# Layer norm, grouped-query attention and quantised gated MLP of a transformer block

A Trainium2 kernel in raw Bass for eight cores, and a series of changes to it. Each change is traced through the code, then its result is given.

The kernel normalises 2048 tokens, projects Q, K and V, runs attention in 32 units of 16 score steps, and fills tensor-engine gaps with Q and output projections. It adds the residual for eight 128-token tiles (0 to 3 in the W fill tiles, 4 to 7 in `x2_tile` and `tile7`), then normalises and transposes them into the four `B_` blocks, and forms the sums XS(1), XS(3), XS(4), XS(6) and XS(7). Sixty-four `gu_unit` calls each compute seven block products in place of eight, from weights that `center` shifts by -128 and `wsum` combines, and a down projection follows. The large SBUF tensors share one arena addressed in KB, and matmul results lie in four two-bank PSUM tensors, PS_A to PS_D. Each engine runs its own list in trace order, and only explicit waits on counting semaphores (PE, ACT, DVE, GP and others for DMAs) order one engine against another.

## The inputs

The reference program's inputs, by name, type and shape, before any split over the cores:

~~~text
L0_attn_x: float32 [4, 2048, 2048]
L0_attn_Wq: float32 [2048, 2048]
L0_attn_bq: float32 [2048]
L0_attn_Wk: float32 [2048, 512]
L0_attn_bk: float32 [512]
L0_attn_Wv: float32 [2048, 512]
L0_attn_bv: float32 [512]
L0_attn_Wo: float32 [2048, 2048]
L0_attn_bo: float32 [2048]
L0_ffn_gate_w: int32 [8192, 2048]
L0_ffn_gate_scale: float32 [8192]
L0_ffn_up_w: int32 [8192, 2048]
L0_ffn_up_scale: float32 [8192]
L0_ffn_down_w: int32 [2048, 8192]
L0_ffn_down_scale: float32 [2048]
~~~

## The kernel

This version passes the check below. Parts that the changes do not touch are left out, as marked.

~~~python
import numpy as np
import ml_dtypes
import concourse.bass as bass
import concourse.mybir as mybir
from concourse.bass_utils import run_bass_kernel_spmd
from contextlib import ExitStack
F32 = mybir.dt.float32
BF16 = mybir.dt.bfloat16
I32 = mybir.dt.int32
U8 = mybir.dt.uint8
AF = mybir.ActivationFunctionType
ALU = mybir.AluOpType
AX = mybir.AxisListType
P = 128
D = 2048
S = 2048
TOK = 1024
KVD = 512
NH, NKV, HD = 32, 8, 64
II = 8192
EPS = 1e-5
KB = 1024
ARENA_BYTES = 203 * KB
def _pair_of_head(h):
    j2, r = divmod(h, 8)
    if r < 4:
        return 4 * j2 + r, 0
    return 4 * j2 + (r - 4), 64
def _heads_of_pair(pj):
    j2, i = divmod(pj, 4)
    return 8 * j2 + i, 8 * j2 + 4 + i
def build_program():
    nc = bass.Bass("TRN2", target_bir_lowering=False)
    xt = nc.dram_tensor("xt", [S, D], F32, kind="ExternalInput")
    wq = nc.dram_tensor("wq", [16, P, D], F32, kind="ExternalInput")
    wk = nc.dram_tensor("wk", [P, II], F32, kind="ExternalInput")
    wv = nc.dram_tensor("wv", [P, II], F32, kind="ExternalInput")
    wo = nc.dram_tensor("wo", [4, P, II], F32, kind="ExternalInput")
    bq2 = nc.dram_tensor("bq2", [P, 16], F32, kind="ExternalInput")
    bk2 = nc.dram_tensor("bk2", [P, 4], F32, kind="ExternalInput")
    bvb = nc.dram_tensor("bvb", [P, KVD], F32, kind="ExternalInput")
    bob = nc.dram_tensor("bob", [P, D], F32, kind="ExternalInput")
    gwt = nc.dram_tensor("gwt", [32, P, 4096], I32, kind="ExternalInput")
    uwt = nc.dram_tensor("uwt", [32, P, 4096], I32, kind="ExternalInput")
    dwt = nc.dram_tensor("dwt", [4, 8, P, 4096], I32, kind="ExternalInput")
    gs2 = nc.dram_tensor("gs2", [P, 64], F32, kind="ExternalInput")
    us2 = nc.dram_tensor("us2", [P, 64], F32, kind="ExternalInput")
    dsb_d = nc.dram_tensor("dsb", [P, D], F32, kind="ExternalInput")
    ident_d = nc.dram_tensor("ident", [P, P], BF16, kind="ExternalInput")
    out_d = nc.dram_tensor("out", [TOK, D], F32, kind="ExternalOutput")
    x2d = nc.dram_tensor("x2d", [TOK, D], F32, kind="Internal")
    hmd = nc.dram_tensor("hmd", [12, P, D], BF16, kind="Internal")
    with ExitStack() as ctx:
        def sbuf(name, shape, dtype):
            return ctx.enter_context(nc.sbuf_tensor(name, shape, dtype))
        def psum(name, shape, dtype):
            return ctx.enter_context(nc.psum_tensor(name, shape, dtype))
# ... lines 58 to 60 left out
        def bfv(off, cols):
            return vb[:, off // 2: off // 2 + cols]
        def f32v(off, cols):
            return vf[:, off // 4: off // 4 + cols]
# ... lines 65 to 73 left out
        PS_A = psum("PS_A", [P, 1024], F32)
        PS_B = psum("PS_B", [P, 1024], F32)
        PS_C = psum("PS_C", [P, 1024], F32)
        PS_D = psum("PS_D", [P, 1024], F32)
        PS_TR = PS_D.bitcast(BF16)
        SEM = {}
        for _s in (["XDC", "XDI", "BOB", "WK", "WV"]
# ... lines 81 to 90 left out
            SEM[_s] = ctx.enter_context(nc.semaphore(_s))
        PE = SEM["PE"]
        ACT = SEM["ACT"]
        DVE = SEM["DVE"]
        GP = SEM["GP"]
        EL = {"t": [], "v": [], "s": [], "y": [], "g": []}
        C = dict(pe=0, act=0, dve=0, gp=0)
        DC = {k: 0 for k in SEM}
        def y_dma(sname, out, in_):
            s = SEM[sname]
            EL["y"].append(lambda e, o=out, i=in_:
                           e.dma_start(o, i).then_inc(s, 16))
            DC[sname] += 16
            return DC[sname]
        def g_dma(sname, out, in_):
            s = SEM[sname]
            EL["g"].append(lambda e, o=out, i=in_:
                           e.dma_start(o, i).then_inc(s, 16))
            DC[sname] += 16
            return DC[sname]
        def _wait(lst, sem, val):
            if val > 0:
                if isinstance(sem, str):
                    sem = SEM[sem]
                lst.append(lambda e, s=sem, v=val: e.wait_ge(s, v))
        def t_wait(sem, val):
            _wait(EL["t"], sem, val)
        def v_wait(sem, val):
            _wait(EL["v"], sem, val)
        def s_wait(sem, val):
            _wait(EL["s"], sem, val)
        def y_wait(sem, val):
            _wait(EL["y"], sem, val)
        def g_wait(sem, val):
            _wait(EL["g"], sem, val)
        def mm(out, l, r, start, stop, inc=False, skip=False):
            if inc:
                C['pe'] += 1
                EL["t"].append(lambda e, o=out, ll=l, rr=r, a=start, b=stop, k=skip:
                               e.matmul(o, ll, rr, start=a, stop=b,
                                        skip_group_check=k).then_inc(PE, 1))
            else:
                EL["t"].append(lambda e, o=out, ll=l, rr=r, a=start, b=stop, k=skip:
                               e.matmul(o, ll, rr, start=a, stop=b,
                                        skip_group_check=k))
            return C['pe']
        def t_trans(out, in_, inc=False):
            if inc:
                C['pe'] += 1
                EL["t"].append(lambda e, o=out, i=in_:
                               e.transpose(o, i, identb[:]).then_inc(PE, 1))
            else:
                EL["t"].append(lambda e, o=out, i=in_:
                               e.transpose(o, i, identb[:]))
            return C['pe']
# ... lines 146 to 158 left out
        def v_op(name, *args, inc=False, chain=False):
            if chain:
                v_wait(DVE, C['dve'])
            if inc:
                C['dve'] += 1
                EL["v"].append(lambda e, n=name, a=args:
                               getattr(e, n)(*a).then_inc(DVE, 1))
            else:
                EL["v"].append(lambda e, n=name, a=args: getattr(e, n)(*a))
            return C['dve']
        def g_op(name, *args):
            C['gp'] += 1
            EL["g"].append(lambda e, n=name, a=args:
                           getattr(e, n)(*a).then_inc(GP, 1))
            return C['gp']
        HT_KB = {0: 82, 1: 0, 2: 66, 3: 130}
        def HT(b, c):
            return bfv((HT_KB[b] + c) * KB, 512)
        def HT_all(b):
            return bfv(HT_KB[b] * KB, 16 * 512).rearrange("p (c n) -> p c n", c=16)
        def KT(j2):
            return bfv((16 + 4 * j2) * KB, 2048)
        def V128(t):
            return bfv((32 + 2 * t) * KB, 1024)
        def CTXT(qh, dc):
            return bfv((66 + 16 * qh + dc) * KB, 512)
        WK = bfv(98 * KB, II)
        WV = bfv(114 * KB, II)
        def WQ(i):
            return bfv((130 + 4 * (i % 4)) * KB, D)
        XT_KB = [146, 154, 170, 178]
        def XT(g):
            return f32v(XT_KB[g % 4] * KB, D)
        def HB(g):
            return bfv((186 + 4 * (g % 3)) * KB, D)
        def PT(n):
            return bfv((146 + 2 * (n % 8)) * KB, 1024)
        def QT(grp, i):
            return bfv((162 + 4 * (grp % 2) + i) * KB, 512)
        def CTU(u):
            return f32v((170 + 4 * (u % 2)) * KB, 1024)
        REC = f32v(178 * KB, 1024)
        BOB = f32v(182 * KB, D)
        def XC(w):
            return f32v((190 + 2 * (w % 4)) * KB, 512)
        def half(ps, i):
            return ps[:, (i % 2) * 512:(i % 2) * 512 + 512]
# ... lines 206 to 210 left out
        ORDER = [8, 9, 10, 11, 12, 13, 14, 15, 0, 1, 2, 3, 4, 5, 6, 7]
        xd_x, dve_mv, act_r, dve_n, pe_tr = {}, {}, {}, {}, {}
        ev0, ev1, pe_v, dve_v1, pe_k, act_k = {}, {}, {}, {}, {}, {}
        xd_consts = [0]
        def ld_x(g):
            y_wait(DVE, dve_n.get(g - 4, 0))
            xd_x[g] = ("XD%d" % (g % 4), y_dma(
                "XD%d" % (g % 4), XT(g), xt[ORDER[g] * P:(ORDER[g] + 1) * P, :]))
# ... lines 219 to 225 left out
        def rstd(k):
            s_wait(DVE, dve_mv[k])
            s_act(mv[k % 8][:, 2:3], mv[k % 8][:, 1:2], AF.Ln,
                  bias=epsb[:], inc=True)
            act_r[k] = s_act(mv[k % 8][:, 3:4], mv[k % 8][:, 2:3], AF.Exp,
                             scale=-0.5, inc=True, chain=True)
        def normalise(k, dst, src):
            v_wait(ACT, act_r[k])
            dve_n[k] = v_op("tensor_scalar", dst, src, mv[k % 8][:, 0:1],
                            mv[k % 8][:, 3:4], ALU.subtract, ALU.mult, inc=True)
        def stats1(g):
            v_wait(*xd_x[g])
            for c in range(4):
                v_op("bn_stats", bns[g % 8][:, c * 6:(c + 1) * 6],
                     XT(g)[:, c * 512:(c + 1) * 512], inc=True)
            dve_mv[g] = v_op("bn_aggr", mv[g % 8][:, 0:2], bns[g % 8][:],
                             inc=True, chain=True)
            rstd(g)
        def norm1(g):
            v_wait(PE, pe_tr.get((g - 3, 1), 0))
            normalise(g, HB(g), XT(g))
        def tr1(g):
            if g == 0:
                t_wait("XDI", xd_ident)
            t_wait(DVE, dve_n[g])
            for h in range(2):
                if g:
# ... lines 253 to 258 left out
        def trdst(g, h):
            b, bt = divmod(ORDER[g], 4)
            return (HT_all(b)[:, h * 8:(h + 1) * 8, bt * P:(bt + 1) * P],
                    PS_TR[:, h * 1024:(h + 1) * 1024]
                    .rearrange("p (c n) -> p c n", c=8))
        def trev(g):
            v_wait(PE, pe_tr[(g, 0)])
            ev0[g] = v_op("tensor_copy", *trdst(g, 0), inc=True)
            s_wait(PE, pe_tr[(g, 1)])
            ev1[g] = s_act(*trdst(g, 1), AF.Copy, inc=True)
        def vproj(g):
            b, bt = divmod(ORDER[g], 4)
            if g == 0:
                t_wait("WV", wd_wv)
            t_wait(DVE, max(ev0[g], dve_v1.get(g - 2, 0)))
            t_wait(ACT, ev1[g])
            for c in range(16):
                mm(half(PS_A, g), HT(b, c)[:, bt * P:(bt + 1) * P],
                   WV[:, c * 512:(c + 1) * 512], start=(c == 0), stop=(c == 15),
                   inc=(c == 15))
            pe_v[g] = C['pe']
        def vev(g):
            if g == 0:
                v_wait("XDC", xd_consts[0])
            v_wait(PE, pe_v[g])
            dve_v1[g] = v_op(
                "tensor_add",
                V128(ORDER[g]).rearrange("p (k n) -> p k n", k=8)[:, :, 0:64],
                half(PS_A, g).rearrange("p (k n) -> p k n", k=8),
                bvbb.rearrange("p (k n) -> p k n", k=8), inc=True)
        def kproj(i):
# ... lines 290 to 294 left out
            t_wait(DVE, ev0[g])
            t_wait(ACT, max(ev1[g], act_k.get(i - 2, 0)))
            for c in range(16):
                mm(half(PS_B, i), WK[:, c * 512 + m * P:c * 512 + (m + 1) * P],
                   HT(b, c), start=(c == 0), stop=(c == 15), inc=(c == 15))
            pe_k[i] = C['pe']
        def kev(i):
            b, m = ORDER[4 * (i // 4)] // 4, i % 4
            s_wait(PE, pe_k[i])
            act_k[i] = s_act(KT(m)[:, b * 512:(b + 1) * 512], half(PS_B, i),
                             AF.Identity, bias=bk2b[:, m:m + 1], inc=True)
        QLOC = [0, 2, 1, 3]
        wd_wq, pe_q, dve_q = {}, {}, {}
        def qmi(k):
            return 4 * ((k // 4) % 4) + QLOC[k % 4]
        def ld_wq(k):
            wd_wq[k] = ("WQ%d" % (k % 4),
                        g_dma("WQ%d" % (k % 4), WQ(k), wq[qmi(k), :, :]))
        def q_mm(k, c, ps):
            mm(ps, WQ(k)[:, c * P:(c + 1) * P], HT(k // 16, c),
               start=(c == 0), stop=(c == 15), inc=(c == 15))
            pe_q[k] = C['pe']
        def q_ev(k, ps):
            v_wait(PE, pe_q[k])
            for hh in range(2):
                pj, base = _pair_of_head(2 * qmi(k) + hh)
                dve_q[k] = v_op(
                    "tensor_scalar_add", QT(k // 4, pj % 4)[base:base + 64, :],
                    ps[hh * 64:(hh + 1) * 64, :],
                    bq2b[hh * 64:(hh + 1) * 64, qmi(k):qmi(k) + 1], inc=(hh == 1))
# ... lines 325 to 377 left out
        def ld_wo(i, n, kb):
            wd_wo[i] = ("WO%d" % (i % 4), g_dma("WO%d" % (i % 4),
                                                bfv(kb * KB, II), wo[n, :, :]))
        units = [(qh, pj) for qh in range(2) for pj in range(16)]
        act_e, pe_s, pe_x, dve_ct, dve_nm = {}, {}, {}, {}, {}
        XSCHED = {4: [0], 5: [1, 2], 6: [3], 7: [4, 5]}
        for s_ in range(8, 18):
            XSCHED[s_] = [s_ - 2]
        def scores(n):
# ... lines 387 to 391 left out
            if n == 0:
                t_wait(DVE, dve_0)
                t_wait(ACT, act_0)
            t_wait(ACT, act_e.get(n - 2, 0))
            if kc == 0 and i == 0 and grp:
                t_wait(DVE, dve_q[4 * grp + 3])
            mm(ps[:, 0:512], KT(j2)[0:64, kc * P:(kc + 1) * P],
# ... lines 399 to 406 left out
        def context(u, kc):
# ... lines 408 to 412 left out
            if kc == 0:
                t_wait(DVE, dve_ct.get(u - 1, 0))
            for hh in range(2):
                mm(PS_C[:, hh * 512:(hh + 1) * 512],
# ... lines 417 to 420 left out
        def divide(u):
            qh, pj = units[u]
            v_wait(PE, pe_x[16 * u + 15])
            v_wait(DVE, dve_nm.get(u - 2, 0))
            dve_ct[u] = v_op("tensor_copy", CTU(u), PS_C[:], inc=True)
            v_wait(DVE, max(dve_ct[u], dve_nm.get(u - 1, 0)))
            for hh in range(2):
                cs = slice(hh * 512, hh * 512 + 512)
                r = v_op("reciprocal", REC[0:64, cs], CTU(u)[64:128, cs], inc=True)
            for hh, h in enumerate(_heads_of_pair(pj)):
                cs = slice(hh * 512, hh * 512 + 512)
                b = (h % 2) * 64
                if hh == 0:
# ... lines 434 to 439 left out
        def fill_bank():
            k = fill_n[0]
            fill_n[0] += 1
            if k >= 2:
                t_wait(DVE, fill_free[k - 2])
            return k, half(PS_D, k)
# ... lines 446 to 461 left out
        def ld_xc(w):
            if w >= 4:
                y_wait("X2C%d" % (w % 4), xd_x2c[w - 4])
            n, tm = divmod(w, 4)
            xd_xc[w] = ("XC%d" % (w % 4), y_dma(
                "XC%d" % (w % 4), XC(w),
                xt[tm * P:(tm + 1) * P, n * 512:(n + 1) * 512]))
        def bo_xc(w):
            g_wait(*xd_xc[w])
            if w == 0:
                g_wait("BOB", xd_bob)
            n = w // 4
            gp_xc[w] = g_op("tensor_tensor", XC(w), XC(w),
                            BOB[:, n * 512:(n + 1) * 512], ALU.add)
        WO_KB = {0: 98, 1: 114, 2: 98, 3: 114}
# ... lines 477 to 479 left out
            bo_xc(w)
            t_wait(*wd_wo[n])
            t_wait(DVE, dve_nm[15])
            for dc in range(16):
                mm(ps, CTXT(0, dc)[:, tm * P:(tm + 1) * P],
                   bfv(WO_KB[n] * KB, II)[:, dc * 512:(dc + 1) * 512],
                   start=(dc == 0), stop=(dc == 15), inc=(dc == 15))
                if dc == 15:
                    pe_w[w] = C['pe']
                    v_wait(PE, pe_w[w])
                    v_wait(GP, gp_xc[w])
                    dve_w2[w] = v_op("tensor_tensor", XC(w), ps, XC(w), ALU.add,
                                     inc=True)
                    fill_free[f] = dve_w2[w]
                    v_wait(DVE, dve_w2[w])
                    dve_bn[w] = v_op("bn_stats", bns[tm][:, n * 6:(n + 1) * 6],
                                     XC(w), inc=True)
                    y_wait(DVE, dve_bn[w])
                    xd_x2c[w] = y_dma(
                        "X2C%d" % tm, x2d[tm * P:(tm + 1) * P,
                                          n * 512:(n + 1) * 512], XC(w))
                    if w + 4 < 16:
                        ld_xc(w + 4)
                    if w in (3, 7):
                        g_wait(PE, pe_w[w])
                        ld_wo(2 + w // 4, 2 + w // 4, WO_KB[2 + w // 4])
                yield
        def filler():
            for k in range(4, 20):
                yield from q_tile(k)
            k, w = 20, 0
            for pat in ("QQWQQWW", "QWQWQWQ", "QWQWQWQ", "WWWWWWW"):
                for c in pat:
                    if c == "Q":
                        yield from q_tile(k)
                        k += 1
                    else:
                        yield from w_tile(w)
                        w += 1
        F0 = [1, 1, 3, 2, 1, 0, 1, 0, 1, 1, 1, 1, 1, 1, 1, 0]
        F1 = [2, 1, 4, 4, 2, 0, 2, 0, 2, 2, 1, 2, 2, 1, 2, 1]
        FU0 = [0] * 8 + [2] * 8
        g_wait(PE, pe_0)
        ld_wo(0, 0, 98)
        ld_wo(1, 1, 114)
        fill = filler()
        for n in range(514):
            u, s = divmod(n, 16)
            if n < 512:
                scores(n)
            for uu, ss in ((u - 1, s + 16), (u, s)):
                if 0 <= uu < 32:
                    for kc in XSCHED.get(ss, ()):
                        context(uu, kc)
                        if kc == 15:
                            divide(uu)
            if n < 512:
                for _ in range((FU0 if u == 0 else F0 if u < 16 else F1)[s]):
                    next(fill)
            if n == 16 * 16:
                y_wait(PE, pe_0)
                for w in range(4):
                    ld_xc(w)
        for _ in fill:
            raise AssertionError
        def blk(kb, cols=512):
            return bfv(kb * KB, cols)
        SEQ = [0, 1, 4, 2, 5, 3, 6, 7]
        XR_KB = {0: 16, 1: 24, 4: 56, 2: 40, 5: 170, 3: 16, 6: 24, 7: 16}
        XR_PREV = {3: 0, 6: 1, 7: 3}
        def XR(tm):
            return f32v(XR_KB[tm] * KB, D)
        def HB2(tm):
            return bfv((198, 146)[SEQ.index(tm) % 2] * KB, D)
        XS_KB = {4: 32, 3: 40, 6: 48, 7: 56, 1: 150}
        def XS(j):
            return bfv(XS_KB[j] * KB, 4096)
        RAW_KB = [190, 98, 106, 114]
        def RAW(i):
            return bfv(RAW_KB[i % 4] * KB, 4096)
        SUM_KB = [158, 122]
        SUM_IDX = {5: 0, 1: 1, 2: 2, 7: 3, 6: 4}
        def SUM(i, j):
            return bfv((SUM_KB[i % 2] + 2 * SUM_IDX[j]) * KB, 1024)
        def WT(s):
            return f32v((132 + 4 * s) * KB, 512)
        def VT(s):
            return f32v((134 + 4 * s) * KB, 512)
        GS_IDX = {11: 0, 12: 1, 21: 2, 22: 3}
        def GSL(j):
            return bfv((140 + GS_IDX[j]) * KB, 512)
        PSALL = [PS_A, PS_B, PS_C, PS_D]
        def BK(i):
            return PSALL[i // 2][:, (i % 2) * 512:(i % 2) * 512 + 512]
        H2_KB = {(0, 0): 66, (1, 0): 74, (0, 1): 82, (1, 1): 90}
        def B_(hh, th):
            return bfv(H2_KB[(hh, th)] * KB, 4096).rearrange("p (c n) -> p c n", c=8)
        def xsv(j):
            return XS(j).rearrange("p (c n) -> p c n", c=8)
        hm_free = ([0 + 4 * i for i in range(8)] + [170 + 4 * i for i in range(5)])
        hm_home = {}
        for p_ in range(12):
            hm_home[p_] = [hm_free[p_] + b for b in range(4)]
        later = ([kb + b for kb in hm_free for b in range(4)]
                 + list(range(144, 150)) + [64, 65] + list(range(198, 203))
                 + list(range(74, 90)))
        late_first = later[48:] + later[:48]
        for p_ in range(12, 32):
            hm_home[p_] = late_first[4 * (p_ - 12):4 * (p_ - 12) + 4]
        reload_kb = [32 + 4 * i for i in range(8)] + [150 + 4 * i for i in range(4)]
        def HM(p, isub, th):
            return blk(hm_home[p][isub * 2 + th])
        raw_dma, pe_m, act_cen, dve_sum = {}, {}, {}, {}
        def load_raw(i):
            if i < 64:
                src = (gwt if i % 2 == 0 else uwt)[i // 2, :, :]
            else:
                src = dwt[(i - 64) // 8, DGRP[(i - 64) % 8], :, :]
            raw_dma[i] = ("RW%d" % (i % 4), g_dma("RW%d" % (i % 4), RAW(i), src))
        DGRP = [3, 4, 5, 6, 7, 0, 1, 2]
        def center(i, q):
            if q == 0:
                s_wait(*raw_dma[i])
            v = RAW(i)[:, q * 1024:(q + 1) * 1024]
            act_cen[i] = s_act(v, v, AF.Copy, bias=-128.0, inc=True)
        SUMS = {5: (0, 1, "add"), 1: (0, 3, "add"), 2: (2, 3, "add"),
                7: (1, 3, "subtract"), 6: (2, 0, "subtract")}
        def wsum(i, j):
            qa, qb, op = SUMS[j]
            v_wait(ACT, act_cen[i])
            v_wait(PE, pe_m.get((i - 2, j), 0))
            r = RAW(i)
            dve_sum[(i, j)] = v_op(
                "tensor_tensor", SUM(i, j), r[:, qa * 1024:(qa + 1) * 1024],
                r[:, qb * 1024:(qb + 1) * 1024], ALU_OF[op], inc=True)
        ALU_OF = {"add": ALU.add, "subtract": ALU.subtract}
        xd_xr, pe_wo, dve_x2, gp_xr, xd_x2o = {}, {}, {}, {}, {}
        pe_t2, act_t2, dve_xs = {}, {}, {}
        PS3 = [PS_A, PS_B, PS_C]
        WO2 = [bfv(kb * KB, II) for kb in (0, 130, 98, 114)]
        XRS = {16: 0, 24: 1, 56: 2, 40: 3, 170: 4}
        def n2(tm):
            return 16 + tm
        def ld_xr(tm):
            s = XRS[XR_KB[tm]]
            if tm == 0:
                y_wait(PE, pe_s[447])
            if tm == 1:
                y_wait(PE, pe_s[511])
            if tm in (4, 2):
                y_wait(PE, pe_x[511])
            if tm == 5:
                y_wait(DVE, dve_nm[31])
            if tm in XR_PREV:
                y_wait(DVE, dve_n[n2(XR_PREV[tm])])
            if tm < 4:
                y_wait("X2C%d" % tm, xd_x2c[12 + tm])
                src = x2d
            else:
                src = xt
            xd_xr[tm] = ("XR%d" % s, y_dma("XR%d" % s, XR(tm),
                                           src[tm * P:(tm + 1) * P, :]))
            if tm >= 4:
                g_wait(*xd_xr[tm])
                gp_xr[tm] = g_op("tensor_tensor", XR(tm), XR(tm), BOB, ALU.add)
        def wo_mm(tm, h, dcs):
            for dc in dcs:
                if tm == 4 and h == 0:
                    t_wait(DVE, dve_nm[31 if dc in (13, 15) else 30])
                for n in range(2):
                    mm(PS3[(2 * (tm - 4) + h) % 3][:, n * 512:n * 512 + 512],
                       CTXT(1, dc)[:, (tm - 4) * P:(tm - 3) * P],
                       WO2[2 * h + n][:, dc * 512:(dc + 1) * 512],
                       start=(dc == 0), stop=(dc == 15), inc=(dc == 15 and n == 1))
            pe_wo[(tm, h)] = C['pe']
        DC4 = [d for d in range(16) if d not in (13, 15)]
        def wo_tile(tm):
            if tm == 4:
                t_wait(ACT, act_e[511])
                t_wait(*wd_wo[4])
                t_wait(*wd_wo[5])
                wo_mm(4, 0, DC4)
                t_wait(*wd_wo[3])
                wo_mm(4, 1, DC4)
                wo_mm(4, 0, (13, 15))
                wo_mm(4, 1, (13, 15))
                return
            for h in range(2):
                idx = 2 * (tm - 4) + h
                t_wait(DVE, dve_ct[31] if idx == 2 else
                       dve_x2[(4 + (idx - 3) // 2, (idx - 3) % 2)])
                wo_mm(tm, h, range(16))
        def x2_tile(tm):
            for h in range(2):
                ps = PS3[(2 * (tm - 4) + h) % 3]
                v_wait(PE, pe_wo[(tm, h)])
                v_wait(GP, gp_xr[tm])
                sl = slice(h * 1024, h * 1024 + 1024)
                dve_x2[(tm, h)] = v_op("tensor_tensor", XR(tm)[:, sl], ps[:],
                                       XR(tm)[:, sl], ALU.add, inc=True)
                v_wait(DVE, dve_x2[(tm, h)])
                for c in (2 * h, 2 * h + 1):
                    bn = v_op("bn_stats", bns[tm][:, c * 6:(c + 1) * 6],
                              XR(tm)[:, c * 512:(c + 1) * 512], inc=True)
            y_wait(DVE, dve_x2[(tm, 1)])
            s = XRS[XR_KB[tm]]
            xd_x2o[tm] = y_dma("X2O%d" % s, x2d[tm * P:(tm + 1) * P, :], XR(tm))
            return bn
        def aggr2(tm, bn):
            v_wait(DVE, bn)
            dve_mv[n2(tm)] = v_op("bn_aggr", mv[tm][:, 0:2], bns[tm][:], inc=True)
            rstd(n2(tm))
        def norm2(tm):
            i = SEQ.index(tm)
            if tm < 4:
                v_wait(*xd_xr[tm])
            if i >= 2:
                v_wait(PE, pe_t2[(SEQ[i - 2], 1)])
            normalise(n2(tm), HB2(tm), XR(tm))
        def tr2(tm):
            i = SEQ.index(tm)
            t_wait(DVE, dve_n[n2(tm)])
            for h in range(2):
                if i:
                    t_wait(ACT, act_t2[(SEQ[i - 1], h)])
                else:
                    t_wait(DVE, max(fill_free.values()))
                for c in range(8):
                    c8 = h * 8 + c
                    t_trans(PS_TR[:, h * 1024 + c * P:h * 1024 + (c + 1) * P],
                            HB2(tm)[:, c8 * P:(c8 + 1) * P], inc=(c == 7))
                pe_t2[(tm, h)] = C['pe']
                s_wait(PE, pe_t2[(tm, h)])
                act_t2[(tm, h)] = s_act(
                    B_(h, tm // 4)[:, :, (tm % 4) * P:(tm % 4 + 1) * P],
                    PS_TR[:, h * 1024:(h + 1) * 1024]
                    .rearrange("p (c n) -> p c n", c=8), AF.Copy, inc=True)
        def xs_cols(tm):
            c = slice((tm - 4) * P, (tm - 3) * P)
            v_wait(ACT, act_t2[(tm, 1)] if tm < 7 else ev7["s"])
            if tm == 4:
                v_wait(DVE, dve_n[n2(4)])
                v_wait("X2O2", xd_x2o[4])
            for j, x, y, op in ((1, B_(0, 0), B_(1, 1), ALU.add),
                                (3, B_(0, 1), B_(1, 1), ALU.subtract),
                                (7, B_(1, 0), B_(1, 1), ALU.add),
                                (6, B_(0, 0), B_(0, 1), ALU.add)):
                dve_xs[j] = v_op("tensor_tensor", xsv(j)[:, :, c],
                                 x[:, :, c], y[:, :, c], op, inc=True)
        def tile7():
            for c in range(4):
                ps = PS3[(6 + c // 2) % 3][:, (c % 2) * 512:(c % 2) * 512 + 512]
                if c % 2 == 0:
                    t_wait(DVE, dve_x2[(5, 1) if c == 0 else (6, 0)])
                for dc in range(16):
                    mm(ps, CTXT(1, dc)[:, 384:512],
                       WO2[c][:, dc * 512:(dc + 1) * 512],
                       start=(dc == 0), stop=(dc == 15), inc=(dc == 15))
                v_wait(PE, C['pe'])
                v_wait(GP, gp_xr[7])
                v = XR(7)[:, c * 512:(c + 1) * 512]
                x2 = v_op("tensor_tensor", v, ps, v, ALU.add, inc=True)
                v_wait(DVE, x2)
                bn = v_op("bn_stats", bns[7][:, c * 6:(c + 1) * 6], v, inc=True)
                dve_x2[(7, c // 2)] = x2
                if c == 1:
                    xs4_cols(3)
                    wsum(0, 5)
                    tr2(6)
                if c == 2:
                    xs_cols(6)
            pe_wo[(7, 1)] = C['pe']
            aggr2(7, bn)
            wsum(0, 1)
            y_wait(DVE, x2)
            s_ = XRS[XR_KB[7]]
            xd_x2o[7] = y_dma("X2O%d" % s_, x2d[7 * P:8 * P, :], XR(7))
        def xs4_cols(tm):
            c = slice(tm * P, (tm + 1) * P)
            v_wait(ACT, act_t2[(tm, 1)])
            dve_xs[4] = v_op("tensor_tensor", xsv(4)[:, :, c],
                             B_(1, 0)[:, :, c], B_(0, 0)[:, :, c],
                             ALU.subtract, inc=True)
        def norm7():
            v_wait(ACT, act_r[n2(7)])
            v_wait(PE, pe_t2[(6 - 1, 1)])
            n = {}
            for h in (1, 0):
                sl = slice(h * 1024, h * 1024 + 1024)
                n[h] = v_op("tensor_scalar", HB2(7)[:, sl], XR(7)[:, sl],
                            mv[7][:, 0:1], mv[7][:, 3:4], ALU.subtract, ALU.mult,
                            inc=True)
            for h in (1, 0):
                t_wait(DVE, n[h])
                t_wait(ACT, act_t2[(6, h)])
                for c in range(8):
                    c8 = h * 8 + c
                    t_trans(PS_TR[:, h * 1024 + c * P:h * 1024 + (c + 1) * P],
                            HB2(7)[:, c8 * P:(c8 + 1) * P], inc=(c == 7))
                pe_t2[(7, h)] = C['pe']
                dst = B_(h, 1)[:, :, 384:512]
                src = PS_TR[:, h * 1024:(h + 1) * 1024] \
                    .rearrange("p (c n) -> p c n", c=8)
                if h == 1:
                    v_wait(PE, pe_t2[(7, h)])
                    ev7["v"] = v_op("tensor_copy", dst, src, inc=True)
                else:
                    s_wait(PE, pe_t2[(7, h)])
                    ev7["s"] = s_act(dst, src, AF.Copy, inc=True)
        ev7 = {}
        for tm in (0, 1, 4, 2, 5):
            ld_xr(tm)
        for tm in range(4):
            aggr2(tm, dve_bn[12 + tm])
        norm2(0)
        ld_xr(3)
        norm2(1)
        ld_xr(6)
        wo_tile(4)
        tr2(0)
        tr2(1)
        for i in range(4):
            g_wait("X2C%d" % i, xd_x2c[12 + i])
        g_wait(PE, pe_wo[(4, 1)])
        load_raw(0)
        aggr2(4, x2_tile(4))
        norm2(2)
        norm2(4)
        xs4_cols(0)
        xs4_cols(1)
        wo_tile(5)
        tr2(4)
        tr2(2)
        aggr2(5, x2_tile(5))
        norm2(3)
        ld_xr(7)
        norm2(5)
        xs_cols(4)
        xs4_cols(2)
        wo_tile(6)
        tr2(5)
        tr2(3)
        aggr2(6, x2_tile(6))
        xs_cols(5)
        norm2(6)
        for q in range(4):
            center(0, q)
        tile7()
        g_wait(PE, pe_wo[(7, 1)])
        for i in range(1, 4):
            load_raw(i)
        t_wait(ACT, act_cen[0])
        t_wait(DVE, dve_x2[(7, 0)])
        B11 = [blk(66 + c) for c in range(8)]
        B22 = [blk(90 + c) for c in range(8)]
        def xop(j):
            if j == 2:
                return B11
            if j == 5:
                return B22
            return [XS(j)[:, c * 512:(c + 1) * 512] for c in range(8)]
        def wop(u, j):
            if j == 3:
                src = RAW(u)[:, 0:1024]
            elif j == 4:
                src = RAW(u)[:, 3072:4096]
            else:
                src = SUM(u, j)
            return [src[:, c * P:(c + 1) * P] for c in range(8)]
        xops = {j: xop(j) for j in range(1, 8)}
        act_s5, act_g, dve_w, dve_v, dve_v2 = {}, {}, {}, {}, {}
        dve_t11, dve_t22, dve_hm = {}, {}, {}
        xd_hsp, xd_hrl = {}, {}
        def product(u, j, bank, first, last):
            w = wop(u, j)
            if u == 0 and j in dve_xs:
                t_wait(DVE, dve_xs[j])
            for c in range(8):
                mm(BK(bank), w[c], xops[j][c], start=(first and c == 0),
                   stop=(c == 7), inc=(c == 7), skip=not first)
            pe_m[(u, j)] = C['pe']
        def gu_unit(u):
            p, up = divmod(u, 2)
            ba, bd, be = 3 * up, 3 * up + 1, 3 * up + 2
            W, V = WT(up), VT(up)
            def sums(j):
                if u + 1 < 64:
                    wsum(u + 1, j)
            def cen(q):
                center(u + 2, q)
            def hmid(pos, isub, th, src, ready):
                v_wait(ACT, act_g[(p, pos)])
                if pos == 12 and p == 0:
                    for tm in (4, 5, 6, 7):
                        v_wait("X2O%d" % XRS[XR_KB[tm]], xd_x2o[tm])
                    v_wait(GP, gp_xr[7])
                if pos == 12 and p in hm_war:
                    v_wait("HSP", hm_war[p])
                dve_hm[(p, pos)] = v_op(
                    "scalar_tensor_tensor", HM(p, isub, th), src,
                    us2b[:, 2 * p + isub:2 * p + isub + 1], GSL(pos),
                    ALU.mult, ALU.mult, inc=True)
            def gate(pos, isub, src):
                if p > 0:
                    s_wait(DVE, dve_hm[(p - 1, pos)])
                act_g[(p, pos)] = s_act(
                    GSL(pos), src, AF.Silu,
                    scale=gs2b[:, 2 * p + isub:2 * p + isub + 1], inc=True)
            if u == 0:
                product(0, 4, bd, True, False)
                norm7()
                v_wait(DVE, ev7["v"])
                xs_cols(7)
                for j in (2, 7, 6):
                    wsum(0, j)
                t_wait(DVE, ev7["v"])
            t_wait(DVE, max(dve_sum[(u, 5)], dve_t22.get(u - 2, 0)))
            product(u, 5, be, True, False)
            s_wait(PE, pe_m[(u, 5)])
            if u >= 2:
                if up:
                    s_wait(DVE, dve_hm[(p - 1, 11)])
                else:
                    s_wait(DVE, dve_t11[u - 2])
            act_s5[u] = s_act(W, BK(be), AF.Copy, inc=True)
            if u == 0:
                for q in range(4):
                    center(1, q)
            t_wait(ACT, act_cen[u])
            t_wait(DVE, dve_v2.get(u - 2, 0))
            if u:
                product(u, 4, bd, True, False)
            v_wait(ACT, act_s5[u])
            v_wait(PE, pe_m[(u, 4)])
            dve_w[u] = v_op("tensor_tensor", W, BK(bd), W, ALU.subtract, inc=True)
            sums(5)
            cen(0)
            cen(1)
            t_wait(DVE, max(dve_sum[(u, 1)], dve_t11.get(u - 2, 0)))
            product(u, 1, ba, True, False)
            v_wait(PE, pe_m[(u, 1)])
            v_wait(DVE, dve_w[u])
            if u >= 2 and not up:
                v_wait(ACT, act_g[(p - 1, 22)])
            dve_v[u] = v_op("tensor_tensor", V, BK(ba), W, ALU.add, inc=True)
            sums(1)
            t_wait(ACT, act_s5[u])
            product(u, 3, be, False, False)
            if up:
                v_wait(PE, pe_m[(u, 3)])
                hmid(12, 0, 1, BK(be), None)
            else:
                s_wait(PE, pe_m[(u, 3)])
                gate(12, 0, BK(be))
            sums(2)
            cen(2)
            t_wait(DVE, max(dve_w[u], dve_sum[(u, 2)]))
            product(u, 2, bd, False, True)
            if up:
                v_wait(PE, pe_m[(u, 2)])
                hmid(21, 1, 0, BK(bd), None)
            else:
                s_wait(PE, pe_m[(u, 2)])
                gate(21, 1, BK(bd))
                v_wait(ACT, act_g[(p, 21)])
            v_wait(DVE, dve_v[u])
            dve_v2[u] = v_op("tensor_tensor", V, V, BK(bd), ALU.subtract, inc=True)
            sums(7)
            cen(3)
            t_wait(DVE, max(dve_v[u], dve_sum[(u, 7)]))
            product(u, 7, ba, False, True)
            v_wait(PE, pe_m[(u, 7)])
            dve_t11[u] = v_op("tensor_tensor", W, BK(ba), W, ALU.add, inc=True)
            sums(6)
            if up:
                v_wait(DVE, dve_t11[u])
                hmid(11, 0, 0, W, None)
            else:
                s_wait(DVE, dve_t11[u])
                gate(11, 0, W)
            t_wait(DVE, dve_sum[(u, 6)])
            if up:
                t_wait(DVE, dve_hm[(p, 12)])
            else:
                t_wait(ACT, act_g[(p, 12)])
            product(u, 6, be, False, True)
            v_wait(PE, pe_m[(u, 6)])
            v_wait(DVE, dve_v2[u])
            dve_t22[u] = v_op("tensor_tensor", V, V, BK(be), ALU.add, inc=True)
            if up:
                v_wait(DVE, dve_t22[u])
                hmid(22, 1, 1, V, None)
            else:
                s_wait(DVE, dve_t22[u])
                gate(22, 1, V)
            if u + 4 < 96:
                g_wait(PE, pe_m[(u, 3)])
                g_wait(DVE, dve_sum[(u, 6)])
                load_raw(u + 4)
            if up and p < 12:
                y_wait(DVE, dve_hm[(p, 22)])
                y_wait(DVE, dve_hm[(p, 11)])
                xd_hsp[p] = y_dma("HSP", hmd[p, :, :], blk(hm_home[p][0], 2048))
        hm_war = {}
        for p in range(32):
            if p == 12:
                for p_ in range(12, 32):
# ... lines 987 to 997 left out
        def X2P(tm):
            return f32v(((66 if tm < 4 else 82) + 2 * tm) * KB, 512)
        def TD(i):
            return f32v((132 + 2 * (i % 2)) * KB, 512)
# ... lines 1002 to 1013 left out
        for c in range(32):
# ... lines 1015 to 1017 left out
            t_wait(ACT, act_cen[i])
            if q == 0 and cc >= 5:
                t_wait("HRL%d" % (cc - 5), xd_hrl[cc - 5])
            if q == 0 and cc < 5:
                t_wait(DVE, dve_hm[(4 * grp + 3, 22)])
            for tm in range(8):
# ... lines 1024 to 1028 left out
                for k in range(8):
                    pr, isub = 4 * grp + k // 2, k % 2
                    mm(BK(tm), HM(pr, isub, tm // 4)[:, (tm % 4) * P:
                                                     (tm % 4 + 1) * P],
                       RAW(i)[:, k * 512:(k + 1) * 512],
                       start=(cc == 0 and k == 0), stop=(cc == 7 and k == 7),
                       inc=(k == 7))
                if cc == 7:
                    v_wait(PE, C['pe'])
                    if q == 0 and tm == 0:
                        v_wait("DSB", xd_dsb)
                    n = 8 * q + tm
# ... lines 1041 to 1055 left out
            if c + 2 < 32:
                for k in range(4):
                    center(i + 2, k)
            if cc == 7 and q < 3:
                for tm in range(8):
                    ld_x2(q + 1, tm)
# ... lines 1062 to 1067 left out
        def _(eng):
            for f in EL["t"]:
                f(eng)
        @block.vector
        def _(eng):
            for f in EL["v"]:
                f(eng)
        @block.scalar
        def _(eng):
            for f in EL["s"]:
                f(eng)
        @block.sync
        def _(eng):
            for f in EL["y"]:
                f(eng)
        @block.gpsimd
        def _(eng):
            for f in EL["g"]:
                f(eng)
    return nc
_cache = {}
def _get_program():
    if "p" not in _cache:
        _cache["p"] = build_program()
    return _cache["p"]
# ... lines 1093 to 1140 left out
def kernel(**inputs):
    nc = _get_program()
    in_maps = make_in_maps(inputs)
    res = run_bass_kernel_spmd(nc, in_maps, core_ids=list(range(8)))
    out = np.empty((4, S, D), np.float32)
    for c in range(8):
        b, half = divmod(c, 2)
        out[b, half * TOK:(half + 1) * TOK] = res.results[c]["out"]
    return out
~~~

## The check

Each version is built for the chip and then run in the instruction-level simulator with its race detector on. The run must end, and the outputs must be finite and agree with the reference within bounds. A version can fail by a data race (a PSUM bank conflict among them), a semaphore race, a deadlock, NaN or inf, wrong values, a read of memory that it has not written, or a refusal by the build. The simulator fills memory that was never written with NaN and refuses most reads of bytes that still belong to an earlier tile.

## Change 1, to the kernel above

~~~diff
--- before.py
+++ after.py
@@ -545,7 +545,7 @@
         def blk(kb, cols=512):
             return bfv(kb * KB, cols)
         SEQ = [0, 1, 4, 2, 5, 3, 6, 7]
-        XR_KB = {0: 16, 1: 24, 4: 56, 2: 40, 5: 170, 3: 16, 6: 24, 7: 16}
+        XR_KB = {0: 16, 1: 24, 4: 32, 2: 40, 5: 170, 3: 16, 6: 24, 7: 16}
         XR_PREV = {3: 0, 6: 1, 7: 3}
         def XR(tm):
             return f32v(XR_KB[tm] * KB, D)
@@ -617,7 +617,7 @@
         pe_t2, act_t2, dve_xs = {}, {}, {}
         PS3 = [PS_A, PS_B, PS_C]
         WO2 = [bfv(kb * KB, II) for kb in (0, 130, 98, 114)]
-        XRS = {16: 0, 24: 1, 56: 2, 40: 3, 170: 4}
+        XRS = {16: 0, 24: 1, 32: 2, 40: 3, 170: 4}
         def n2(tm):
             return 16 + tm
         def ld_xr(tm):
@@ -717,9 +717,6 @@
         def xs_cols(tm):
             c = slice((tm - 4) * P, (tm - 3) * P)
             v_wait(ACT, act_t2[(tm, 1)] if tm < 7 else ev7["s"])
-            if tm == 4:
-                v_wait(DVE, dve_n[n2(4)])
-                v_wait("X2O2", xd_x2o[4])
             for j, x, y, op in ((1, B_(0, 0), B_(1, 1), ALU.add),
                                 (3, B_(0, 1), B_(1, 1), ALU.subtract),
                                 (7, B_(1, 0), B_(1, 1), ALU.add),
@@ -741,24 +738,18 @@
                 x2 = v_op("tensor_tensor", v, ps, v, ALU.add, inc=True)
                 v_wait(DVE, x2)
                 bn = v_op("bn_stats", bns[7][:, c * 6:(c + 1) * 6], v, inc=True)
-                dve_x2[(7, c // 2)] = x2
                 if c == 1:
-                    xs4_cols(3)
-                    wsum(0, 5)
-                    tr2(6)
-                if c == 2:
-                    xs_cols(6)
+                    fill_gap()
             pe_wo[(7, 1)] = C['pe']
+            dve_x2[(7, 1)] = x2
             aggr2(7, bn)
-            wsum(0, 1)
             y_wait(DVE, x2)
             s_ = XRS[XR_KB[7]]
             xd_x2o[7] = y_dma("X2O%d" % s_, x2d[7 * P:8 * P, :], XR(7))
-        def xs4_cols(tm):
-            c = slice(tm * P, (tm + 1) * P)
-            v_wait(ACT, act_t2[(tm, 1)])
-            dve_xs[4] = v_op("tensor_tensor", xsv(4)[:, :, c],
-                             B_(1, 0)[:, :, c], B_(0, 0)[:, :, c],
+        def fill_gap():
+            xs_cols(5)
+            v_wait(ACT, act_t2[(3, 1)])
+            dve_xs[4] = v_op("tensor_tensor", xsv(4), B_(1, 0), B_(0, 0),
                              ALU.subtract, inc=True)
         def norm7():
             v_wait(ACT, act_r[n2(7)])
@@ -805,8 +796,6 @@
         aggr2(4, x2_tile(4))
         norm2(2)
         norm2(4)
-        xs4_cols(0)
-        xs4_cols(1)
         wo_tile(5)
         tr2(4)
         tr2(2)
@@ -815,21 +804,20 @@
         ld_xr(7)
         norm2(5)
         xs_cols(4)
-        xs4_cols(2)
         wo_tile(6)
         tr2(5)
         tr2(3)
         aggr2(6, x2_tile(6))
-        xs_cols(5)
         norm2(6)
         for q in range(4):
             center(0, q)
         tile7()
+        tr2(6)
         g_wait(PE, pe_wo[(7, 1)])
         for i in range(1, 4):
             load_raw(i)
         t_wait(ACT, act_cen[0])
-        t_wait(DVE, dve_x2[(7, 0)])
+        t_wait(DVE, max(dve_xs[4], dve_x2[(6, 1)]))
         B11 = [blk(66 + c) for c in range(8)]
         B22 = [blk(90 + c) for c in range(8)]
         def xop(j):
@@ -852,8 +840,6 @@
         xd_hsp, xd_hrl = {}, {}
         def product(u, j, bank, first, last):
             w = wop(u, j)
-            if u == 0 and j in dve_xs:
-                t_wait(DVE, dve_xs[j])
             for c in range(8):
                 mm(BK(bank), w[c], xops[j][c], start=(first and c == 0),
                    stop=(c == 7), inc=(c == 7), skip=not first)
@@ -888,9 +874,10 @@
             if u == 0:
                 product(0, 4, bd, True, False)
                 norm7()
+                xs_cols(6)
                 v_wait(DVE, ev7["v"])
                 xs_cols(7)
-                for j in (2, 7, 6):
+                for j in (5, 1, 2, 7, 6):
                     wsum(0, j)
                 t_wait(DVE, ev7["v"])
             t_wait(DVE, max(dve_sum[(u, 5)], dve_t22.get(u - 2, 0)))
@@ -915,7 +902,7 @@
             sums(5)
             cen(0)
             cen(1)
-            t_wait(DVE, max(dve_sum[(u, 1)], dve_t11.get(u - 2, 0)))
+            t_wait(DVE, max(dve_sum[(u, 1)], dve_t11.get(u - 2, 0), dve_xs[1]))
             product(u, 1, ba, True, False)
             v_wait(PE, pe_m[(u, 1)])
             v_wait(DVE, dve_w[u])
~~~

The change moves XR(4) onto XS(4)'s 32 KB slot, computes XS(4) in one pass inside tile7, shifts several xs_cols, wsum and tr2 calls later, and replaces per-product waits with two. Two things are to be checked: whether the X2O2 store has finished reading XR(4) before fill_gap writes XS(4), and whether the remaining DVE waits order every first-unit product after its XS writes.

`XR_KB` now puts XR(4) at 32 KB, the bytes of XS(4). Its store is queued on the sync queue in `x2_tile(4)`; `ld_xr(7)` is queued there later, after `norm2(3)`. Both transfers span 128 partitions, so both use all 16 DMA engines. The Trainium skill, under "DMA: Bandwidth & Descriptors", states that within one engine's queue a completed later descriptor means an earlier one has finished reading. The gpsimd addition behind `gp_xr[7]` awaits that load, and tile7 executes `v_wait(GP, gp_xr[7])` at c == 0, before `fill_gap()` at c == 1. The store has finished reading. `v_wait(DVE, x2)` likewise puts norm2(4)'s read in the past.

Product 4 waits for `max(dve_xs[4], dve_x2[(6, 1)])`, where fill_gap's tick is the larger and lies past the c == 1 read of PS_A. `wsum(0, 5)` is now traced after `xs_cols(6)` and `xs_cols(7)`, so `dve_sum[(u, 5)]` is a later tick than every write to XS(1), XS(3), XS(7) and XS(6). The tensor engine awaits it before product 5, and products 1, 3, 2, 7 and 6 stand behind that wait.

Verdict: it passes the check.

Result: the version passed the check.

## Change 2, on top of change 1

~~~diff
--- before.py
+++ after.py
@@ -840,6 +840,8 @@
         xd_hsp, xd_hrl = {}, {}
         def product(u, j, bank, first, last):
             w = wop(u, j)
+            if u == 0 and j in dve_xs:
+                t_wait(DVE, dve_xs[j])
             for c in range(8):
                 mm(BK(bank), w[c], xops[j][c], start=(first and c == 0),
                    stop=(c == 7), inc=(c == 7), skip=not first)
~~~

The change puts back, for the first unit only, a tensor-engine wait on dve_xs[j] before each product whose moving operand is an XS(j) buffer. Two things are to be checked: whether each dve_xs[j] read at trace time is the tick of the last write to XS(j), and whether the vector engine can reach that tick without needing a product queued behind the wait.

In the version it starts from, XS(4) has one write, in `fill_gap`, and `product(0, 4, bd, True, False)` is traced after tile7, so it takes that write's tick. The other four buffers are written by `xs_cols(4)`, `xs_cols(5)`, `xs_cols(6)` and `xs_cols(7)` in that trace order. Products 1, 3, 7 and 6 of unit 0 are traced after `xs_cols(7)`, so each reads the tick of columns 384:512, the last write. Keys 2 and 5 are not in `dve_xs`, so those products gain no wait.

For product 4, fill_gap needs `act_t2[(5, 1)]` and `act_t2[(3, 1)]`, whose transposes precede tile7 on the tensor queue. For the rest, `xs_cols(7)` needs `ev7["s"]`, which needs the transposes that `norm7` queues behind product 4 and ahead of product 5. Those need `n[h]` and tile 6's copies, and `tr2(6)` is queued before product 4. No tick depends on a product behind its own wait. `dve_sum[(0, 5)]`, awaited before product 5, is already later than all four.

Verdict: it passes the check.

Result: the version passed the check.

## Change 3, to the kernel above

~~~diff
--- before.py
+++ after.py
@@ -741,7 +741,6 @@
                 x2 = v_op("tensor_tensor", v, ps, v, ALU.add, inc=True)
                 v_wait(DVE, x2)
                 bn = v_op("bn_stats", bns[7][:, c * 6:(c + 1) * 6], v, inc=True)
-                dve_x2[(7, c // 2)] = x2
                 if c == 1:
                     xs4_cols(3)
                     wsum(0, 5)
@@ -749,6 +748,7 @@
                 if c == 2:
                     xs_cols(6)
             pe_wo[(7, 1)] = C['pe']
+            dve_x2[(7, 1)] = x2
             aggr2(7, bn)
             wsum(0, 1)
             y_wait(DVE, x2)
@@ -829,7 +829,7 @@
         for i in range(1, 4):
             load_raw(i)
         t_wait(ACT, act_cen[0])
-        t_wait(DVE, dve_x2[(7, 0)])
+        t_wait(DVE, max(dve_xs[4], dve_x2[(6, 1)]))
         B11 = [blk(66 + c) for c in range(8)]
         B22 = [blk(90 + c) for c in range(8)]
         def xop(j):
@@ -852,8 +852,6 @@
         xd_hsp, xd_hrl = {}, {}
         def product(u, j, bank, first, last):
             w = wop(u, j)
-            if u == 0 and j in dve_xs:
-                t_wait(DVE, dve_xs[j])
             for c in range(8):
                 mm(BK(bank), w[c], xops[j][c], start=(first and c == 0),
                    stop=(c == 7), inc=(c == 7), skip=not first)
@@ -915,7 +913,7 @@
             sums(5)
             cen(0)
             cen(1)
-            t_wait(DVE, max(dve_sum[(u, 1)], dve_t11.get(u - 2, 0)))
+            t_wait(DVE, max(dve_sum[(u, 1)], dve_t11.get(u - 2, 0), dve_xs[1]))
             product(u, 1, ba, True, False)
             v_wait(PE, pe_m[(u, 1)])
             v_wait(DVE, dve_w[u])
~~~

The change drops the first unit's per-product dve_xs[j] waits, adds dve_xs[1] to product 1's wait, and replaces the dve_x2[(7, 0)] wait before the units. Two things are to be checked: whether max(dve_xs[4], dve_x2[(6, 1)]) still covers tile7's reads of PS_A before product 4 writes there, and whether product 3 is ordered after the last write to XS(3).

In tile7, c == 0 and c == 1 use PS_A, and c == 2 and c == 3 use PS_B. Product 4 writes BK(1), the second half of PS_A. `xs4_cols(3)` is traced at c == 1 after that iteration's addition and `bn_stats`, so `dve_xs[4]` is two ticks past the last read of PS_A. The replacement still covers it.

XS(3) receives its last columns, 384:512, from `xs_cols(7)`, whose loop writes j = 1, 3, 7, 6 in that order. The tick of j = 3 is therefore `dve_xs[1]` plus one. Before product 1 the tensor engine waits for `max(dve_sum[(u, 1)], dve_t11.get(u - 2, 0), dve_xs[1])`. `wsum(0, 1)` was traced in tile7, so the maximum is `dve_xs[1]`. Before product 3 stands only `t_wait(ACT, act_s5[u])`, a scalar copy that waited for product 5 alone.

The next DVE wait, on `max(dve_w[u], dve_sum[(u, 2)])`, comes after product 3. Its matmuls can read XS(3) while the vector engine is still one write short of completing it.

Verdict: it fails with a data race.

Result: the version failed with a data race.

~~~text
RaceCondition: Single-core race (core 0)
READ(arena) without proper synchronization with prior op WRITE(arena) which is DVE instruction #449, but this READ is only synchronized with DVE instructions through #448.
Prior Instruction I-12450 : DVE TensorTensor out=[dt.bfloat16@arena_set+20864:[[103936, 128], [512, 8], [1, 128]]] in=[dt.bfloat16@arena_set+42368:[[103936, 128], [512, 8], [1, 128]], dt.bfloat16@arena_set+46464:[[103936, 128], [512, 8], [1, 128]]] op=AluOpType.subtract  update:S[DVE]++1
Current Instruction I-5380 :  PE Matmult out=[dt.float32@PS_B_set:[[1024, 128], [1, 512]]] in=[dt.bfloat16@arena_set+20480:[[103936, 128], [1, 512]], dt.bfloat16@arena_set+97280:[[103936, 128], [1, 128]]] start_tensor_calc=False stop_tensor_calc=False tile_size=(128, 128) tile_position=(0, 0) 
~~~

## Change 4, to the kernel above

This one passes the check and is taken as given; a later change starts from it.

~~~diff
--- before.py
+++ after.py
@@ -915,7 +915,7 @@
             sums(5)
             cen(0)
             cen(1)
-            t_wait(DVE, max(dve_sum[(u, 1)], dve_t11.get(u - 2, 0)))
+            t_wait(DVE, max(dve_sum[(u, 1)], dve_t11.get(u - 2, 0), dve_xs[1]))
             product(u, 1, ba, True, False)
             v_wait(PE, pe_m[(u, 1)])
             v_wait(DVE, dve_w[u])
~~~

## Change 5, on top of change 1

~~~diff
--- before.py
+++ after.py
@@ -808,6 +808,7 @@
         tr2(5)
         tr2(3)
         aggr2(6, x2_tile(6))
+        xs_cols(5)
         norm2(6)
         for q in range(4):
             center(0, q)
~~~

The change adds a call of xs_cols(5) between aggr2(6) and norm2(6), while fill_gap in tile7 still makes the same call. Two things are to be checked: whether the earlier call finds its B_ columns complete and its XS destinations free of live data, and whether the second call's writes to those columns are ordered after the first and before any product reads them.

The added call waits for `act_t2[(5, 1)]`. `tr2(5)` is traced just above it, and tile 1's columns were copied earlier on the scalar engine, so columns 128:256 of all four `B_` blocks are complete. It writes XS(1) at 150 KB, XS(3) at 40, XS(6) at 48 and XS(7) at 56. XR(2) held 40–48 KB, but tile 5's transposes waited for `dve_n[n2(5)]`, a tick after norm2(2). XR(4) lies at 32 KB, outside all four. `tr2(5)` waits on nothing that the call produces, so the vector engine is not blocked.

The second call is in `fill_gap`, at c == 1 of tile7, directly after `v_wait(DVE, x2)` and `bn_stats`. `x2` is a later tick than the four added writes, so the rewrite begins after they have finished, and it stores the same values from unchanged columns. Of the XS buffers product 4 reads only XS(4). Products 1, 3, 7 and 6 stand behind product 5's wait for `dve_sum[(0, 5)]`, traced after `xs_cols(7)` and so after both calls.

Verdict: it passes the check.

Result: the version passed the check.

## Change 6, to the kernel above

~~~diff
--- before.py
+++ after.py
@@ -829,7 +829,7 @@
         for i in range(1, 4):
             load_raw(i)
         t_wait(ACT, act_cen[0])
-        t_wait(DVE, dve_x2[(7, 0)])
+        t_wait(DVE, max(dve_xs[4], dve_x2[(6, 1)]))
         B11 = [blk(66 + c) for c in range(8)]
         B22 = [blk(90 + c) for c in range(8)]
         def xop(j):
~~~

The change replaces the tensor engine's wait on dve_x2[(7, 0)] before the first unit with a wait on the larger of dve_xs[4] and dve_x2[(6, 1)]. Two things are to be checked: whether that tick comes no earlier than tile7's last read of PS_A, whose bank product 4 overwrites, and whether the vector engine reaches it without waiting for later tensor work.

In tile7, `PS3[(6 + c // 2) % 3]` is PS_A for c == 0 and 1, and PS_B for c == 2 and 3. `product(0, 4, bd, True, False)` writes BK(1), the second half of PS_A, which the c == 1 addition reads last. That addition's tick is `dve_x2[(7, 0)]`. After it, `bn_stats` takes the next tick and `xs4_cols(3)` the one after, which becomes `dve_xs[4]`. `dve_x2[(6, 1)]` dates from `x2_tile(6)`, before tile7. The maximum is `dve_xs[4]`, two ticks past the old threshold, so every read of PS_A is covered.

To reach that tick the vector engine needs the c == 0 and c == 1 matmuls through `v_wait(PE, C['pe'])`, `gp_xr[7]`, and `act_t2[(3, 1)]`. The matmuls are queued ahead of the new wait, the gpsimd addition waits for the load of XR(7), and `tr2(3)` is traced before tile7. Nothing on that path is queued on the tensor engine after the wait. Product 4 itself also waits for this same `dve_xs[4]`.

Verdict: it passes the check.

Result: the version passed the check.

## Change 7, on top of change 4

~~~diff
--- before.py
+++ after.py
@@ -741,7 +741,6 @@
                 x2 = v_op("tensor_tensor", v, ps, v, ALU.add, inc=True)
                 v_wait(DVE, x2)
                 bn = v_op("bn_stats", bns[7][:, c * 6:(c + 1) * 6], v, inc=True)
-                dve_x2[(7, c // 2)] = x2
                 if c == 1:
                     xs4_cols(3)
                     wsum(0, 5)
@@ -749,6 +748,7 @@
                 if c == 2:
                     xs_cols(6)
             pe_wo[(7, 1)] = C['pe']
+            dve_x2[(7, 1)] = x2
             aggr2(7, bn)
             wsum(0, 1)
             y_wait(DVE, x2)
@@ -829,7 +829,7 @@
         for i in range(1, 4):
             load_raw(i)
         t_wait(ACT, act_cen[0])
-        t_wait(DVE, dve_x2[(7, 0)])
+        t_wait(DVE, max(dve_xs[4], dve_x2[(6, 1)]))
         B11 = [blk(66 + c) for c in range(8)]
         B22 = [blk(90 + c) for c in range(8)]
         def xop(j):
~~~

The change records only dve_x2[(7, 1)], after tile7's loop, and makes the tensor engine wait for max(dve_xs[4], dve_x2[(6, 1)]) instead of dve_x2[(7, 0)]. Two things are to be checked: whether no remaining reader needs the dve_x2[(7, 0)] entry, and whether the new tick covers tile7's reads of PS_A before product 4 writes BK(1).

`wo_tile` computes idx 2 to 5 for tiles 5 and 6. Index 2 takes `dve_ct[31]`, and 3, 4 and 5 take keys (4, 0), (4, 1) and (5, 0). tile7 reads (5, 1) and (6, 0). The wait before the units was the printed reader of (7, 0), and it now reads (6, 1), which `x2_tile(6)` has set. The single assignment after the loop stores the c == 3 tick under (7, 1), the value the loop left there before.

c == 0 and c == 1 place their results in PS_A, so BK(1), its second half, is last read by the c == 1 addition. `bn_stats` and then `xs4_cols(3)` follow in that iteration, and `dve_xs[4]` is the addition's tick plus two. That exceeds `dve_x2[(6, 1)]`, so the tensor engine passes only after both PS_A reads. `xs4_cols(3)` waits for `act_t2[(3, 1)]`, produced from `tr2(3)` before tile7, so the tick is reachable. Each product of unit 0 that reads an XS buffer keeps its own `dve_xs[j]` wait for the XS writes.

Verdict: it passes the check.

Result: the version passed the check.

## Change 8, to the kernel above

~~~diff
--- before.py
+++ after.py
@@ -717,9 +717,6 @@
         def xs_cols(tm):
             c = slice((tm - 4) * P, (tm - 3) * P)
             v_wait(ACT, act_t2[(tm, 1)] if tm < 7 else ev7["s"])
-            if tm == 4:
-                v_wait(DVE, dve_n[n2(4)])
-                v_wait("X2O2", xd_x2o[4])
             for j, x, y, op in ((1, B_(0, 0), B_(1, 1), ALU.add),
                                 (3, B_(0, 1), B_(1, 1), ALU.subtract),
                                 (7, B_(1, 0), B_(1, 1), ALU.add),
~~~

The change removes the two waits that xs_cols makes for tm == 4, one on dve_n[n2(4)] and one on X2O2. Two things are to be checked: whether norm2(4)'s read of XR(4) is still ordered before the write to XS(7) in the same bytes, and whether the X2O2 store of XR(4) has completed before that write.

XR(4) and XS(7) both occupy 56–64 KB. norm2(4) reads XR(4) and takes tick `dve_n[n2(4)]`. `tr2(4)` makes the tensor engine wait for that tick, and the scalar copy `act_t2[(4, 1)]` waits for those transposes. `xs_cols(4)` keeps `v_wait(ACT, act_t2[(tm, 1)] if tm < 7 else ev7["s"])`, so the vector read is ordered before the write.

The other reader is the store queued in `x2_tile(4)`, which reads XR(4) from the DMA engines and signals X2O2 by 16. It starts after `dve_x2[(4, 1)]`, and neither norm2(4) nor tr2(4) depends on its end. In this phase the vector engine's remaining DMA-backed waits ahead of `xs_cols(4)` are for XR(0) to XR(3) and, through gpsimd, XR(4) and XR(5). All those loads are queued on sync before the store, so their completion says nothing about it. `ld_xr(7)` is queued after the store, but `v_wait(GP, gp_xr[7])` comes only in tile7.

The j == 7 addition can therefore write the first columns of XS(7) while the store is still reading those bytes, putting sums of transposed activations into x2d.

Verdict: it fails with a data race.

Result: the version failed with a data race.

~~~text
RaceCondition: Single-core race (core 0)
WRITE(arena) without proper synchronization with prior op READ(arena) that updates X2O2 to 16, but this WRITE only waited on X2O2 >= 0. The prior op is SDMA packets on HWDGE queue of SP (qSPDynamicHW) engines 0,1,2,3,4,5,6,7,8,9,10,11,12,13,14,15 (#62 on engine 0).
Prior Instruction I-17254 :  SP DMACopy out=[dt.float32@x2d_set+1048576:[[2048, 128], [1, 2048]]] in=[dt.float32@arena_set+14336:[[51968, 128], [1, 2048]]] queue=qSPDynamicHW mode=Copy oob_is_err=True cce_op=AluOpType.bypass single_packet=False ant_dge_precooked=True  update:S[X2O2]+=16
[cut]
~~~

## Change 9, on top of change 6

~~~diff
--- before.py
+++ after.py
@@ -825,6 +825,7 @@
         for q in range(4):
             center(0, q)
         tile7()
+        tr2(6)
         g_wait(PE, pe_wo[(7, 1)])
         for i in range(1, 4):
             load_raw(i)
~~~

The change adds a call of tr2(6) after tile7, which already makes that call inside its loop. Two things are to be checked: whether the second call's transposes into PS_TR wait for the scalar engine's copies out of the first, and whether its copies into the B_ columns are ordered against xs_cols(6), which reads those columns on the vector engine.

Each `tr2(6)` call waits, for half h, on `t_wait(ACT, act_t2[(SEQ[i - 1], h)])`. `SEQ.index(6)` is 6, so the key is tile 3, in both calls. The first call transposes into PS_TR, which is PS_D, and queues scalar copies out of it. Between the calls the tensor queue holds the c == 2 and c == 3 matmuls and the old `t_wait(DVE, dve_x2[(6, 0)])`. The second call repeats the wait on `dve_n[n2(6)]`, which reaches back through `act_r[n2(6)]` to tile 6's rstd. The four `center(0, q)` operations follow that on the scalar engine, and only then the first call's copies. Nothing makes the tensor engine wait for them.

The second place does hold: `rstd` of tile 7 makes the scalar engine wait for `dve_mv[n2(7)]`, a vector tick after `xs_cols(6)`, ahead of the second copies.

The break is in PS_D. The second call's h == 0 transposes write the bank that the first call's h == 0 copy reads, on the same partitions. The Trainium skill's page "PSUM — Partial Sum Buffer" says the hardware does not arbitrate such accesses and raises an error.

Verdict: it fails with a data race.

Result: the version failed with a data race.

~~~text
PsumBankConflict: PSUM bank conflict (core 0): PE WRITE(PS_D) and the earlier Activation READ(PS_D) both use PSUM bank 6, partitions 0-31, and nothing orders them: the earlier instruction is Activation instruction #607 and engine PE is only synchronized with Activation instructions through #602. Two engines may not access one 2048-byte PSUM bank within the same 32-partition quadrant at the same time, reads included and whether or not their bytes overlap (here partitions 0-127 on Activation and 0-127 on PE): the bank is one single-ported RAM per partition and the hardware does not arbitrate. On trn2 the NEFF runs to completion and NRT reports TRAINIUM_NC_ERROR_TYPE_PSUM_COLLISION (NRT_EXEC_COMPLETED_WITH_ERR, code 1004), a colliding read can return corrupted data and a colliding Activation or DVE write is mostly dropped; measured for every pairing of a PE write, an Activation read or write and a DVE read or write in one block, clean across quadrants and across banks. Order the two with a semaphore wait, or put them on different banks. (neuron-cc's scheduler fences such pairs, in a pass concourse does not run; Tile serializes the accesses to each PSUM bank.)
[cut]
~~~
